# A change to a kernel

A Trainium2 kernel in raw Bass. Each change is traced through the code before it is run; then its result is given, and at the end why.

## The inputs

From the reference program:

~~~python
kernel_name = 'mk_decoder_preln_d1_seqx_r4_e64f81'
~~~

The reference program's inputs, by name, type and shape:

~~~text
x: float32 [8, 256, 512]
ctx_2048: float32 [8, 256, 512]
L0_attn_Wq: float32 [512, 512]
L0_attn_Wk: float32 [512, 128]
L0_attn_Wv: float32 [512, 128]
L0_attn_Wo: float32 [512, 512]
L0_xattn_ssm_kernel: float32 [32, 512]
L0_xattn_D: float32 [32]
L0_ffn_w_gate: float32 [2048, 512]
L0_ffn_w_up: float32 [2048, 512]
L0_ffn_w_down: float32 [512, 2048]
L0_ffn_subln_weight: float32 [2048]
~~~

## The kernel

This version passes the check below. Parts that the changes do not touch are left out, as marked.

~~~python
from contextlib import ExitStack
import concourse.bass as bass
from concourse import mybir
ALU = mybir.AluOpType
ACT = mybir.ActivationFunctionType
AX = mybir.AxisListType
BF16 = mybir.dt.bfloat16
F32 = mybir.dt.float32
F32R = mybir.dt.float32r
I32 = mybir.dt.int32
P = 128
B, T, C = 8, 256, 512
TT = T // P
CK = C // P
HKV, G, DH = 4, 4, 32
HQ = HKV * G
NV = TT * HKV
H2, HD = 32, 8
L = C
LB = L // P
PAIRS = HD * (HD + 1) // 2
WIDE = 64
CW = HD + HD // 2
SHIFTS = 3
EW = CW
KROW = 640
FF = 2048
NT = B * TT
WCH = 12
PIECES = WCH * FF // C
LN_EPS, RMS_EPS, SUB_EPS, Q_EPS = 1e-5, 1.1920929e-07, 1e-6, 1e-5
RSQRT_GUESS = float(0x5F3759DF)
MAGIC = 12582912.0
class Signal:
    def __init__(self, sem, per):
        self.sem, self.per = sem, per
    def at(self, turn, n):
        return turn * self.per + n
def wait(eng, signal, turn, n):
    eng.wait_ge(signal.sem, signal.at(turn, n))
def apart(eng):
    eng.nop(nofuse=True)
def some(n):
    return not isinstance(n, int) or n > 0
def spread(ap, n):
    return ap[:, :, None].broadcast_to([ap.shape[0], ap.shape[1], n])
def attention(nc, ctx, m, x, xt, ctxt, wq, wv, wo, ssm, dskip, wall, krows):
    def sb(name, shape, dt=F32):
        return ctx.enter_context(nc.sbuf_tensor(name, shape, dt))
    def sig(name, per=1):
        return Signal(ctx.enter_context(nc.semaphore(name)), per)
    NH = HKV + HQ
# ... lines 53 to 77 left out
    SB, MB, OB, TB = m.ps[:, 0:2, :], m.ps[:, 2:4, :], m.ps[:, 4:6, :], m.ps[:, 6:8, :]
# ... lines 79 to 101 left out
    def score(n):
        return n // 2 % HKV, n % 2, n // (2 * HKV)
# ... lines 104 to 106 left out
        def next_rows(i):
            wait(sp, s_q, i, 2)
            sp.dma_start(xt_s, xt[bass.ds(i + 1, 1)].rearrange("o p k t -> (o p) k t")).then_inc(d_xt.sem, 16)
        def spread_q(i):
            wait(sp, s_qhi, i, 2)
            wait(sp, s_qlo, i, 2)
            for kv in range(HKV):
                for row in range(4):
                    sp.dma_start(qx[row * DH:(row + 1) * DH, kv, :], qpart[row % 2][kv * DH:(kv + 1) * DH, :]
                                 ).then_inc(d_qx[kv].sem, 16)
# ... lines 117 to 158 left out
    def _(pe):
        def column_sums(bank, w, done):
            for k in range(CK):
                mm = pe.matmul(bank, m.ones[:], w[:, k, :], start=(k == 0), stop=(k == CK - 1))
            mm.then_inc(done.sem, 1)
        def v(i, t, rows=xt_s):
            if t == 0 and rows is xt_s:
# ... lines 166 to 171 left out
            if t == TT - 1:
                mm.then_inc(s_v.sem, 1)
        def q(i, t, k, rows=xt_s):
            mm = pe.matmul(MB[:, t, :], rows[:, k, t * P:(t + 1) * P], wq_s[:, k, :],
                           start=(k == 0), stop=(k == CK - 1))
            if k == CK - 1:
                mm.then_inc(s_q.sem, 1)
        def q_transpose(i, after=True):
            wait(pe, s_klo, i, 1)
            for t in range(TT):
                wait(pe, s_qn, i, t + 1)
                if after and t == 0:
                    wait(pe, s_q2e, i - 2, 1)
                for k in range(CK):
                    mm = pe.transpose(TB[:, t, k * P:(k + 1) * P], qn[:, t, k * P:(k + 1) * P], m.ident[:])
                mm.then_inc(s_qt.sem, 1)
        def k_transpose(i):
            for kv in range(HKV):
                for t in range(TT):
                    mm = pe.transpose(MB[:, kv // 2, (kv % 2 * TT + t) * P:(kv % 2 * TT + t + 1) * P],
                                      kparts[:, t * HKV + kv, :, :, :].rearrange("p a b d -> p (a b d)"), m.ident[:])
                if kv % 2 == 1:
                    mm.then_inc(s_kt.sem, 1)
        def scores(i, n):
            kv, s, gp = score(n)
# ... lines 197 to 204 left out
        def q2_transpose(i, t, has_next=True):
# ... lines 206 to 212 left out
            for k in range(CK):
                mm = pe.transpose(TB[:, t, k * P:(k + 1) * P], xn2[:, t, k * P:(k + 1) * P], m.ident[:])
            mm.then_inc(s_q2t.sem, 1)
        def sum_weights(i, gp, has_prev):
            wait(pe, s_ps, i, HKV * (gp + 1))
            if gp == 0 and has_prev:
                wait(pe, s_x1, i - 1, 2)
            for kv in range(HKV):
                mm = pe.matmul(weight_bank[gp][kv * DH:(kv + 1) * DH, :], m.ones[:, 0:DH], pts[:, (gp * HKV + kv) % 6, :],
                               start=True, stop=True)
            mm.then_inc(s_den.sem, 1)
        def sum_values(i, gp, s, has_prev):
            if s == 0:
# ... lines 226 to 233 left out
            if s == TT - 1:
                mm.then_inc(s_pv.sem, 1)
        def project(i, k):
            wait(pe, s_y, i, max(k, 1))
            for t in range(TT):
                mm = pe.matmul(OB[:, t, :], yt[:, k, t * P:(t + 1) * P], wo_s[:, k, :],
                               start=(k == 0), stop=(k == CK - 1))
                if k == CK - 1:
                    mm.then_inc(s_wo.sem, 1)
        def turn(i, has_prev=True, has_next=True):
            scores(i, 0)
            scores(i, 1)
            for t in range(TT):
                if has_next:
                    v(i + 1, t)
                scores(i, 2 + t)
            for n in range(TT * CK):
                if has_next:
                    q(i + 1, n // CK, n % CK)
                if n == 6:
                    sum_weights(i, 0, has_prev)
                scores(i, 4 + n)
            scores(i, 12)
            sum_values(i, 0, 0, has_prev)
            scores(i, 13)
            sum_values(i, 0, 1, has_prev)
            scores(i, 14)
            if has_prev:
                q2_transpose(i - 1, 0, has_next)
            scores(i, 15)
            for s in range(TT):
                sum_values(i, 1, s, has_prev)
            sum_weights(i, 1, has_prev)
            if has_next:
                q_transpose(i + 1, after=has_prev)
            if not has_prev:
                pe.wait_ge(d_wo.sem, 16)
            for k in range(2):
                project(i, k)
            if has_next:
                k_transpose(i + 1)
            else:
                pe.wait_ge(c_sum.sem, 1)
                pe.matmul(MB[:, 0, 0:3], m.ones[:], wsum[:], start=True, stop=True).then_inc(c_tot.sem, 1)
            if has_prev:
                q2_transpose(i - 1, 1, has_next)
            for k in range(2, CK):
                project(i, k)
# ... lines 282 to 294 left out
        q_transpose(0, after=False)
# ... lines 296 to 311 left out
    def _(act):
        v = TB[:, 0, 0:TT * P]
        def k_square(i):
            wait(act, s_v, i, 1)
            act.activation(sq[:, :, 0:P], v.rearrange("p (t n) -> p t n", t=TT), ACT.Square).then_inc(s_sq.sem, 1)
        def k_high(i):
            act.copy(kparts[:, :, 0, :, :].bitcast(F32R),
                     v.rearrange("p (n d) -> p n d", d=DH)[:, :, None, :].broadcast_to([P, NV, 2, DH])
                     ).then_inc(s_khi.sem, 1)
        def v_copy(i, first=False):
            if not first:
                wait(act, s_vo, i - 1, 1)
            act.copy(vn.rearrange("p t n -> p (t n)"), v).then_inc(s_vn.sem, 1)
        def q_square(i, t):
            wait(act, s_q, i, t + 1)
            act.activation(sq[:, t, P:P + C], MB[:, t, :], ACT.Square).then_inc(s_sq.sem, 1)
        def qk_out(i):
            def q_high(t):
                wait(act, s_qt, i, t + 1)
                act.copy(qpart[0].rearrange("p (g t) -> p g t", g=G)[:, :, t * P:(t + 1) * P].bitcast(F32R),
                         TB[:, t, :].rearrange("p (k t) -> p k t", k=CK)).then_inc(s_qhi.sem, 1)
# ... lines 333 to 338 left out
        def exponential(i, n):
            kv, s, gp = score(n)
            if n == 0:
                wait(act, s_ks, i, 1)
            wait(act, s_sc, i, n + 1)
            c = s * HKV + kv
            act.activation(pt[:, s, kv, gp * C:(gp + 1) * C], SB[:, n % 2, :],
                           ACT.Exp, scale=kscale[:, c:c + 1]).then_inc(s_e.sem, 1)
        def q2_out(i, t):
            wait(act, s_q2t, i, t + 1)
            act.copy(m.qo.rearrange("p l b n -> p l (b n)")[:, :, bass.ds(i * T + t * P, P)],
                     TB[:, t, :].rearrange("p (k t) -> p k t", k=CK)).then_inc(s_q2e.sem, 1)
# ... lines 351 to 359 left out
        def weight_sums(i):
            for r in range(2):
                act.wait_ge(d_ws[r].sem, i * 16)
                act.activation(wst[:, r, :], wst[:, r, :], ACT.Abs,
                               accum_out=m.wabs[:, bass.ds((i - 1) * 2 + r, 1)]).then_inc(s_abs.sem, 1)
        def turn(i, has_prev=True, has_next=True):
            for n in range(3):
                exponential(i, n)
            if has_next:
                if has_prev:
                    wait(act, s_sso, i - 1, 2)
                k_square(i + 1)
            exponential(i, 3)
            if has_next:
                k_high(i + 1)
            exponential(i, 4)
            if has_next:
                v_copy(i + 1)
            for n in range(5, 8):
                exponential(i, n)
            if has_next:
                q_square(i + 1, 0)
            for n in range(8, 11):
                exponential(i, n)
            if has_next:
                q_square(i + 1, 1)
            for n in range(11, 16):
                exponential(i, n)
            if has_prev:
                q2_out(i - 1, 0)
            if has_next:
                qk_out(i + 1)
            if has_prev:
                q2_out(i - 1, 1)
            if has_next and has_prev:
                weight_sums(i)
            project(i, has_prev)
# ... lines 397 to 410 left out
    def _(dve):
        def row(i, t):
            return m.x[:, bass.ds(t * B + i, 1), :].rearrange("p o c -> p (o c)")
        def layer_norm_stats(i, stats, mv, ve, bn, agg, var):
            apart(dve)
            for t in range(TT):
                nc.vector.bn_stats(stats[:, t, :], row(i, t)).then_inc(bn.sem, 1)
            for t in range(TT):
                wait(dve, bn, i, t + 1)
                apart(dve)
                nc.vector.bn_aggr(mv[:, t, :], stats[:, t, :]).then_inc(agg.sem, 1)
            wait(dve, agg, i, 2)
            nc.vector.tensor_scalar(ve[:], mv[:, :, 1], LN_EPS, None, ALU.add).then_inc(var.sem, 1)
        def rows_var(i, first=False):
            if not first:
                wait(dve, s_rs1, i - 1, 1)
            layer_norm_stats(i, stats, mv, ve1, s_bn1, s_mv1, s_ve1)
            nc.vector.tensor_scalar(ev1[:], mv[:, :, 1], LN_EPS, RMS_EPS, ALU.add, ALU.mult).then_inc(s_ev1.sem, 1)
        def centre(w, sums, summed, done):
            dve.wait_ge(summed.sem, 1)
            nc.vector.scalar_tensor_tensor(w, sums, -1.0 / C, w, ALU.mult, ALU.add).then_inc(done.sem, 1)
        def k_low(i):
            wait(dve, s_khi, i, 1)
            wait(dve, s_vn, i, 1)
            nc.vector.tensor_tensor(kparts[:, :, 1, :, :].bitcast(F32R),
                                    TB[:, 0, 0:TT * P].rearrange("p (n d) -> p n d", d=DH)[:, :, None, :]
                                    .broadcast_to([P, NV, 2, DH]),
                                    kparts[:, :, 0, :, :], ALU.subtract).then_inc(s_klo.sem, 1)
        def qk_sums(i, t, after=False):
            wait(dve, s_sq, i, t + 2)
            if after:
                wait(dve, s_q2e, i - 3, 2)
            nc.vector.tensor_reduce(ssq[:, t, :], sq[:, t, :].rearrange("p (n d) -> p n d", d=DH),
                                    AX.X, ALU.add).then_inc(s_ssq.sem, 1)
        def qk_norms(i):
            wait(dve, s_ssq, i, 2)
# ... lines 447 to 455 left out
            for k in range(3):
# ... lines 457 to 460 left out
                wait(dve, s_nr, i, 3 * k + 4)
                nc.vector.scalar_tensor_tensor(rqk[:], nt, 1.5, rqk[:], ALU.add, ALU.mult).then_inc(s_nr.sem, 1)
        def q_normalise(i):
            wait(dve, s_nr, i, 11)
            for t in range(TT):
                nc.vector.tensor_tensor(qn[:, t, :].rearrange("p (h d) -> p h d", d=DH),
                                        MB[:, t, :].rearrange("p (h d) -> p h d", d=DH),
                                        spread(rqk[:, t, HKV:NH], DH), ALU.mult
                                        ).then_inc(s_qn.sem, 1)
        def k_scales(i, first=False):
            if not first:
                wait(dve, s_e, i - 1, 16)
            nc.vector.tensor_scalar(kscale.rearrange("p (t k) -> p t k", t=TT), rqk[:, :, 0:HKV], 1.0, None, ALU.mult).then_inc(s_ks.sem, 1)
        def q_low(i):
            for t in range(TT):
                low, high = (qp.rearrange("p (g t) -> p g t", g=G)[:, :, t * P:(t + 1) * P]
                             for qp in (qpart[1], qpart[0]))
                wait(dve, s_qhi, i, t + 1)
                nc.vector.tensor_tensor(low.bitcast(F32R), TB[:, t, :].rearrange("p (k t) -> p k t", k=CK), high,
                                        ALU.subtract).then_inc(s_qlo.sem, 1)
        y = yt.rearrange("p g t -> p (g t)")
        pieces = ((0, 0, C), (1, 0, C // 2), (1, C // 2, C))
        def invert_sums(i, n):
            gp, a, b = pieces[n]
            wait(dve, s_den, i, gp + 1)
            nc.vector.reciprocal(y[:, gp * C + a:gp * C + b], weight_bank[gp][:, a:b]).then_inc(s_rd.sem, 1)
        def outputs(i, n):
            gp, a, b = pieces[n]
            wait(dve, s_pv, i, gp + 1)
            wait(dve, s_rd, i, n + 1)
            nc.vector.tensor_tensor(y[:, gp * C + a:gp * C + b], value_bank[gp][:, a:b], y[:, gp * C + a:gp * C + b],
                                    ALU.mult).then_inc(s_y.sem, 1)
        def residual(i):
            wait(dve, s_sso, i, 2)
            nc.vector.tensor_scalar(ve3[:], sso[:], 1.0 / C, RMS_EPS, ALU.mult, ALU.add).then_inc(s_ve3.sem, 1)
            wait(dve, s_ro, i, 1)
            for t in range(TT):
                nc.vector.scalar_tensor_tensor(row(i, t), OB[:, t, :], ro[:, t:t + 1], row(i, t),
                                               ALU.mult, ALU.add).then_inc(s_x1.sem, 1)
            wait(dve, s_x1, i, 2)
            layer_norm_stats(i, stats2, mv2, ve4, s_bn2, s_mv2, s_ve4)
        def residual_norm(i):
            wait(dve, s_rs4, i, 1)
            for t in range(TT):
                nc.vector.tensor_scalar(xn2[:, t, :], row(i, t), mv2[:, t, 0:1], rs4[:, t:t + 1],
                                        ALU.subtract, ALU.mult).then_inc(s_xn2.sem, 1)
        def weight_sums():
            dve.wait_ge(s_abs.sem, WCH)
            nc.vector.tensor_reduce(wsum[:], m.wabs.rearrange("p (w k) -> p w k", w=3), AX.X, ALU.add
                                    ).then_inc(c_sum.sem, 1)
        def weight_means():
            dve.wait_ge(c_tot.sem, 1)
            nc.vector.tensor_scalar(m.wmean[:], MB[:, 0, 0:3], 1.0 / (FF * C), Q_EPS, ALU.mult, ALU.max
                                    ).then_inc(c_mean.sem, 1)
            dve.wait_ge(c_mean.sem, 1)
            nc.vector.reciprocal(wrec[:], m.wmean[:]).then_inc(c_scale.sem, 1)
            dve.wait_ge(c_scale.sem, 1)
            nc.vector.tensor_copy(m.wscale.rearrange("p (w k) -> p w k", w=3), spread(wrec[:], PIECES // 3))
        def turn(i, has_prev=True, has_next=True, more=True, older=True):
            if has_prev:
                residual(i - 1)
            if has_next:
                k_low(i + 1)
            if has_prev:
                residual_norm(i - 1)
            if has_next:
                qk_sums(i + 1, 0, after=older)
                invert_sums(i, 0)
                qk_sums(i + 1, 1)
                qk_norms(i + 1)
                q_normalise(i + 1)
            else:
                weight_sums()
                invert_sums(i, 0)
            outputs(i, 0)
            if has_next:
                q_low(i + 1)
            for n in (1, 2):
                invert_sums(i, n)
                outputs(i, n)
            if has_next:
                k_scales(i + 1)
            else:
                weight_means()
            if more:
                rows_var(i + 2)
        nc.vector.memset(half[:], -0.5).then_inc(c_half.sem, 1)
        nc.vector.memset(m.ones[:], 1.0).then_inc(c_ones.sem, 1)
        nc.vector.memset(m.magic[:, 0:1], MAGIC).then_inc(c_ones.sem, 1)
        nc.vector.memset(m.magic[:, 1:2], -MAGIC).then_inc(c_ones.sem, 1)
        nc.vector.memset(kp[:, 0:P - 1], 0.0).then_inc(c_pad.sem, 1)
        nc.vector.memset(kp[:, P - 1 + L:KROW], 0.0).then_inc(c_pad.sem, 1)
# ... lines 553 to 568 left out
        dve.wait_ge(d_k.sem, 32)
        nc.vector.tensor_tensor(kp[:, P - 1:P], kp[:, P - 1:P], dk[:], ALU.add).then_inc(c_kp.sem, 1)
        dve.wait_ge(d_x.sem, TT * 16)
        turn(0, has_prev=False, older=False)
# ... lines 573 to 580 left out
    def _(pool):
        def power(out, var, signal_in, signal_out, i):
            wait(pool, signal_in, i, 1)
            nc.gpsimd.tensor_tensor(out[:], var[:], half[:], ALU.pow).then_inc(signal_out.sem, 1)
        def values(i, first=False):
            wait(pool, s_vn, i, 1)
            if not first:
                wait(pool, s_pv, i - 1, 2)
            wait(pool, s_rs1, i, 1)
            apart(pool)
            nc.gpsimd.tensor_tensor(vo[:], vn[:], spread(rs1[:], P), ALU.mult).then_inc(s_vo.sem, 1)
        def add_weights(i, n, has_prev):
            gp, kv = n // HKV, n % HKV
            wait(pool, s_e, i, 2 * (n + 1))
            if n == 6:
                wait(pool, s_den, i, 1)
            elif n == 0 and has_prev:
                wait(pool, s_den, i - 1, 2)
            nc.gpsimd.tensor_tensor(pts[:, n % 6, :], pt[:, 0, kv, gp * C:(gp + 1) * C],
                                    pt[:, 1, kv, gp * C:(gp + 1) * C], ALU.add).then_inc(s_ps.sem, 1)
        def turn(i, has_prev=True, has_next=True):
            if has_prev:
                power(ro, ve3, s_ve3, s_ro, i - 1)
            add_weights(i, 0, has_prev)
            if has_prev:
                power(rs4, ve4, s_ve4, s_rs4, i - 1)
            for n in range(1, 2 * HKV):
                add_weights(i, n, has_prev)
            if has_next:
                power(rs1, ve1, s_ve1, s_rs1, i + 1)
                values(i + 1)
        nc.gpsimd.memset(m.ident[:], 0.0).then_inc(c_ident.sem, 1)
        pool.wait_ge(c_ident.sem, 1)
        nc.gpsimd.affine_select(out=m.ident[:], in_=m.ident[:], compare_op=ALU.not_equal, fill=1.0, base=0,
# ... lines 615 to 629 left out
def load_toeplitz(eng, m, krows, h, r):
    eng.dma_start(m.toep[r][:], bass.AP(krows.tensor, h * KROW, [[1, P], [1, L]])).then_inc(m.d_toep[r].sem, 16)
def load_context(eng, m, ctxt, h, r):
    eng.dma_start(m.ctx[r].rearrange("p n d -> p (n d)"), ctxt[bass.ds(h, 1)].rearrange("o p n -> (o p) n")
                  ).then_inc(m.d_ctx[r].sem, 16)
def window(t, at, *dims):
    return bass.AP(t.tensor, t.offset + at, [t.ap[0], *[list(d) for d in dims]])
def context_products(nc, m, r, first):
    c, kv = m.ctx[r][:], m.kv[r].rearrange("p l (b s) -> p (l b) s", s=PAIRS)
    n = HD // 2 - first
    whole = nc.gpsimd.tensor_tensor(window(kv, first, (PAIRS, LB * B), (1, n), (HD // 2, HD)),
                                    window(c, 0, (CW, LB * B), (0, n), (1, HD)),
                                    window(c, first, (CW, LB * B), (1, n), (1, HD)), ALU.mult)
    if first == 0:
        whole.then_inc(m.s_sq.sem, 1)
    return nc.gpsimd.tensor_tensor(kv[:, :, HD * HD // 2:PAIRS], c[:, :, 0:HD // 2], c[:, :, HD // 2:HD], ALU.mult)
def convolutions(pe, m, r):
    for lb in range(LB):
        for d in range(lb + 1):
            mm = pe.matmul(m.ps[:, LB * r + lb, :].rearrange("p (b s) -> p b s", s=WIDE)[:, :, 0:PAIRS],
                           m.toep[r][:, d * P:(d + 1) * P],
                           m.kv[r][:, lb - d, :].rearrange("p (b s) -> p b s", s=PAIRS),
                           start=(d == 0), stop=(d == lb))
    return mm
def convolve(nc, ctx, m, ctxt, wall, krows):
    def sb(name, shape, dt=F32):
        return ctx.enter_context(nc.sbuf_tensor(name, shape, dt))
    def sig(name, per=1):
        return Signal(ctx.enter_context(nc.semaphore(name)), per)
    NB = LB * B
# ... lines 660 to 670 left out
    PR, H = H2 // 2, HD // 2
    def sums(r):
        return m.ps[:, LB * r:LB * (r + 1), :].rearrange("p l (b s) -> p (l b) s", s=WIDE)
# ... lines 674 to 683 left out
    def add_up(dve, h, r):
        dve.wait_ge(s_z1.sem, h + 1)
        dve.wait_ge(s_z2.sem, h + 1)
        apart(dve)
        nc.vector.tensor_reduce(qo[:, :, bass.ds(h * HD, HD)], z[r][:], AX.X, ALU.add).then_inc(s_red.sem, 1)
    def sync(sp):
        def toeplitz(i, r):
            sp.wait_ge(m.s_conv.sem, 2 * i + r - 1)
            load_toeplitz(sp, m, krows, 2 * i + r, r)
        def context(i, r):
            sp.wait_ge(m.s_kv.sem, 2 * i + r - 1)
            sp.wait_ge(s_sq.sem, 2 * i + r - 1)
            load_context(sp, m, ctxt, 2 * i + r, r)
        def weights(i, s, first=False):
            if not first:
                sp.wait_ge(s_tern.sem, 3 * i + s - 2)
            sp.dma_start(wst[:, s, :], wall[bass.ds(3 * i + s, 1)].rearrange("o p n -> (o p) n")
                         ).then_inc(d_wc[s].sem, 16)
        for s in range(3):
            weights(0, s, first=True)
        with sp.Fori(1, PR - 1) as i:
            toeplitz(i, 0)
            context(i + 1, 0)
            toeplitz(i, 1)
            weights(i, 0)
            weights(i, 1)
            context(i + 1, 1)
            weights(i, 2)
        for r in range(2):
            toeplitz(PR - 1, r)
        for s in range(3):
            weights(PR - 1, s)
    def gpsimd(pool):
        def multiply_shifted(h, r, first=False):
            pool.wait_ge(s_ys.sem, h + 1)
            pool.wait_ge(s_qd.sem, h + 1)
            if not first:
                pool.wait_ge(s_red.sem, h - 1)
            nc.gpsimd.tensor_tensor(z[r][:, :, :, HD - SHIFTS:HD].rearrange("p n j s -> p n s j"),
                                    window(ys[r][:], SHIFTS - 1, (SHIFTS * EW, NB), (EW - 1, SHIFTS), (1, HD)),
                                    window(qd[r][:], HD - 1, (2 * HD, NB), (-1, SHIFTS), (1, HD)), ALU.mult
                                    ).then_inc(s_z2.sem, 1)
        def turn(i, r, first=False):
            h = 2 * i + r
            pool.wait_ge(m.s_conv.sem, h - 1)
            pool.wait_ge(m.d_ctx[r].sem, 16 * (i + 1))
            context_products(nc, m, r, 1).then_inc(m.s_kv.sem, 1)
            multiply_shifted(h - 2, r, first)
        for r in range(2):
            turn(1, r, first=True)
        with pool.Fori(2, PR) as i:
            for r in range(2):
                turn(i, r)
        for r in range(2):
            multiply_shifted(H2 - 2 + r, r)
    def tensor(pe):
        def conv(h, r, heads_loaded):
            pe.wait_ge(m.d_toep[r].sem, heads_loaded * 16)
            pe.wait_ge(m.s_kv.sem, h + 1)
            pe.wait_ge(s_sq.sem, h + 1)
            convolutions(pe, m, r).then_inc(m.s_conv.sem, 1)
        conv(1, 1, 1)
        with pe.Fori(1, PR) as i:
            for r in range(2):
                pe.wait_ge(s_z1.sem, 2 * i + r - 1)
                conv(2 * i + r, r, i + 1)
    def scalar(act):
        def empty(h, r, first=False):
            act.wait_ge(m.s_conv.sem, h + 1)
            if not first:
                act.wait_ge(s_z2.sem, h - 1)
            y = sums(r)[:, :, 0:H * HD].rearrange("p n (i d) -> p n d i", d=H)[:, :, 1:H, :]
            act.copy(ys[r][:, :, :, SHIFTS:SHIFTS + HD], y)
            act.copy(ys[r][:, :, :, 0:SHIFTS], y[:, :, :, HD - SHIFTS:HD]).then_inc(s_ys.sem, 1)
        def squares(h, r, loads):
            act.wait_ge(m.d_ctx[r].sem, loads * 16)
            act.activation(window(m.kv[r].rearrange("p l n -> p (l n)"), 0, (PAIRS, NB), (H, HD)),
                           m.ctx[r][:, :, 0:HD], ACT.Square).then_inc(s_sq.sem, 1)
        def double(h, r, first=False):
            if not first:
                act.wait_ge(s_z1.sem, h - 1)
                act.wait_ge(s_z2.sem, h - 1)
            act.copy(qd[r][:], qo[:, :, bass.ds(h * HD, HD)][:, :, None, :].broadcast_to([P, NB, 2, HD])
                     ).then_inc(s_qd.sem, 1)
        def ternary(i, s):
            n = 3 * i + s
            act.wait_ge(d_wc[s].sem, (i + 1) * 16)
            apart(act)
            act.activation(wst[:, s, :], wst[:, s, :], ACT.Identity, bias=m.magic[:, 0:1],
                           scale=m.wscale[:, bass.ds(n, 1)]).then_inc(s_rnd.sem, 1)
            act.wait_ge(s_rnd.sem, n + 1)
            apart(act)
            act.activation(wt[:, bass.ds(n, 1), :].rearrange("p o n -> p (o n)"),
                           wst[:, s, :], ACT.Sign, bias=m.magic[:, 1:2]).then_inc(s_tern.sem, 1)
        def turn(i, first=False):
            for r in range(2):
                empty(2 * i + r, r, first)
                squares(2 * i + r + 2, r, i + 2)
                ternary(i, 2 * r)
                double(2 * i + r + 2, r)
                if r == 0:
                    ternary(i, 1)
        for r in range(2):
            double(r, r, first=True)
        turn(0, first=True)
        with act.Fori(1, PR - 1) as i:
            turn(i)
        for r in range(2):
            empty(H2 - 2 + r, r)
        for s in range(3):
            ternary(PR - 1, s)
    def vector(dve):
        multiply(dve, 0, 0)
        multiply(dve, 1, 1)
        add_up(dve, 0, 0)
        with dve.Fori(1, PR - 1) as i:
            for r in range(2):
                dve.wait_ge(s_red.sem, 2 * i + r - 1)
                multiply(dve, 2 * i + r, r)
                add_up(dve, 2 * i + r - 1, 1 - r)
    return sync, tensor, scalar, vector, gpsimd, multiply, add_up
def ffn(nc, ctx, m, g, out, multiply, add_up):
    def sb(name, shape, dt=F32):
        return ctx.enter_context(nc.sbuf_tensor(name, shape, dt))
    def two(name, shape, dt=F32):
        return [sb(f"{name}{r}", shape, dt) for r in range(2)]
    def sig(name, per=1):
        return Signal(ctx.enter_context(nc.semaphore("f_" + name)), per)
    IC = FF // C
    FK = FF // P
    gate_w, up_w = m.wt[:, 0:4, :], m.wt[:, 4:8, :]
    down_w = m.wt[:, 8:12, :].rearrange("p a (b n) -> p (a b) n", n=C)
# ... lines 816 to 819 left out
    identb = sb("identb", [P, P], BF16)
# ... lines 821 to 830 left out
    act_w = [m.big[:, 0:FF], m.big[:, FF:2 * FF]]
    act32 = m.big[:, 2 * FF:3 * FF]
    act8 = [y.bitcast(BF16)[:, 0:FF] for y in ys]
    act8t = two("act8t", [P, FK, P], BF16)
    mb4 = sb("mb4", [P, IC])
    cc, sm, var, r4, cr, mb, bm, rb, qs = (sb(n, [P, 1]) for n in (
        "cc", "sm", "var", "r4", "cr", "mb", "bm", "rb", "qs"))
    fd = two("fd", [P, 1])
    ot = two("ot", [P, C])
    GB, UB, TB, DB = m.ps[:, 0:2, :], m.ps[:, 2:4, :], m.ps[:, 4, :], m.ps[:, 7, :]
    xn = m.ps[:, 5, :]
    tbb = TB.bitcast(BF16)
    first_banks, first_rows = [GB[:, 0, :], GB[:, 1, :]], UB[:, 0, :].bitcast(BF16)
    d_g, c_ident, c_half, c_w3 = (sig(n) for n in ("g_in", "ident", "half", "w3"))
    s_turned, s_x2, s_bn, s_mv, s_ve, s_rs, s_xn = (sig(n) for n in (
        "turned", "x2", "bn", "mv", "ve", "rs", "xn"))
    s_mx, s_cl, s_rc, s_s127, s_cx, s_cx2, s_cf = (sig(n) for n in ("mx", "cl", "rc", "s127", "cx", "cx2", "cf"))
    s_x32, s_xq, s_xqt, s_xqe = (sig(n) for n in ("x32", "xq", "xqt", "xqe"))
    s_g, s_u, s_rl, s_r2, s_a, s_as, s_w, s_mb4 = (sig(n, IC) for n in ("g", "u", "rl", "r2", "a", "as", "w", "mb4"))
    s_sm, s_cc, s_var, s_r4, s_mb, s_cr, s_bm, s_rb, s_qs, s_fd = (sig(n) for n in (
        "sm", "cc", "var", "r4", "mb", "cr", "bm", "rb", "qs", "fd"))
    s_a32, s_a8, s_dn, s_fin = (sig(n) for n in ("a32", "a8", "dn", "fin"))
    d_a8t, d_xqt = ([sig(f"d_{n}{r}") for r in range(2)] for n in ("a8t", "xqt"))
    d_place = sig("d_place", 16)
    d_o = [sig("d_o0"), sig("d_o1")]
    outv = out.rearrange("b (t p) c -> (b t) p c", p=P)
    def schedule(turn, fori):
        turn(0, 0, after=False, last=False)
        turn(1, 1, last=False)
        turn(2, 0, pair=1, final_first=False)
        turn(3, 1, pair=1)
        turn(4, 0, pair=2)
        turn(5, 1, pair=2, stores=1)
        with fori(3, NT // 2 - 1) as i:
            for r in range(2):
                turn(2 * i + r, r, pair=i, stores=i - 2 + r)
        turn(NT - 2, 0, pair=NT // 2 - 1, stores=NT // 2 - 3, rows=False)
        turn(NT - 1, 1, pair=NT // 2 - 1, stores=NT // 2 - 2, rows=False, more=False)
    def sync(sp):
        def place(t, half=0):
            sp.dma_start(conv_part[:], qo[:, :, bass.ds(t * T - half * (B * T - P), P)]).then_inc(d_place.sem, 16)
        def place_next(t, half=0):
            wait(sp, s_turned, t - 1, 1)
            place(t, half)
        def store(t, r, half=0):
            wait(sp, s_fin, t, 1)
            sp.dma_start(outv[bass.ds(t * TT - half * (NT - 1), 1)].rearrange("o p c -> (o p) c"), ot[r][:]
                         ).then_inc(d_o[r].sem, 16)
        def turn_act(t, r):
            wait(sp, s_a8, t, 1)
            apart(sp)
            sp.dma_start(act8t[r][:], act8[r], transpose=True).then_inc(d_a8t[r].sem, 16)
        def turn_rows(t, r, first=False):
            if not first:
                wait(sp, s_u, t - 2, IC)
                apart(sp)
            wait(sp, s_xq, t, 1)
            apart(sp)
            sp.dma_start(xqt[r][:], xq[r][:], transpose=True).then_inc(d_xqt[r].sem, 16)
        sp.wait_ge(m.s_red.sem, H2 // 2)
        place(2)
        sp.wait_ge(m.s_tern.sem, PIECES)
        sp.dma_start(gb[:], g.rearrange("(o n) -> o n", o=1).broadcast_to([P, FF])).then_inc(d_g.sem, 16)
        place_next(3)
        turn_rows(1, 1, first=True)
# ... lines 896 to 906 left out
        place_next(B, 1)
        turn_act(3, 1)
        turn_rows(6, 0)
        store(2, 0)
        with sp.Fori(3, 5) as i:
            for r in range(2):
                place_next(2 * i + r + 3, 1)
                turn_act(2 * i + r - 2, r)
                turn_rows(2 * i + r + 1, 1 - r)
                store(2 * i + r - 3, 1 - r)
        place_next(13, 1)
        turn_act(8, 0)
        turn_rows(11, 1)
        store(7, 1)
        for t in range(11, NT - 1):
            if t + 3 < NT:
                place_next(t + 3, 1)
            turn_act(t - 2, t % 2)
            turn_rows(t + 1, (t + 1) % 2)
            store(t - 3, (t + 1) % 2, 1)
        for t in range(NT - 3, NT):
            turn_act(t, t % 2)
            store(t - 1, (t - 1) % 2, 1)
        store(NT - 1, 1, 1)
        for r in range(2):
            sp.wait_ge(d_o[r].sem, 16 * NT // 2)
    def tensor(pe):
        def turn_conv_part(t, part=conv_part, bank=TB):
            if part is conv_part:
                wait(pe, d_place, t - 2, 16)
                wait(pe, s_x2, t - 1, 1)
            for k in range(LB):
                mm = pe.transpose(bank[:, k * P:(k + 1) * P], part[:, k, :], m.ident[:])
            mm.then_inc(s_turned.sem, 1)
        def turn_first_rows():
            wait(pe, s_xq, 0, 1)
            for k in range(CK):
                mm = pe.transpose(first_rows[:, k * P:(k + 1) * P], xq[0][:, k * P:(k + 1) * P], identb[:])
            mm.then_inc(s_xqt.sem, 1)
        def down(t, r, turned, first=False):
            pe.wait_ge(d_a8t[r].sem, turned * 16)
            if first:
                pe.wait_ge(m.s_tern.sem, PIECES)
            else:
                wait(pe, s_fin, t - 1, 1)
            for k in range(FK):
                mm = pe.matmul(DB, act8t[r][:, k, :], down_w[:, k, :], start=(k == 0), stop=(k == FK - 1))
            mm.then_inc(s_dn.sem, 1)
        def turn(t, r, after=True, last=True, rows=True, more=True, pair=0, stores=0, final_first=True):
            if after:
                pe.wait_ge(d_xqt[r].sem, (pair + r) * 16)
            else:
                wait(pe, s_xqe, t, 1)
            for n in range(IC):
                if n >= 2:
                    wait(pe, s_a, t, n - 1)
                elif after:
                    wait(pe, s_a, t - 1, n + 3)
                for bank, wt, s in ((GB, gate_w, s_g), (UB, up_w, s_u)):
                    for k in range(CK):
                        mm = pe.matmul(bank[:, n % 2, :], xqt[r][:, k, :], wt[:, k, n * C:(n + 1) * C],
                                       start=(k == 0), stop=(k == CK - 1))
                    mm.then_inc(s.sem, 1)
                if n == 0 and rows:
                    turn_conv_part(t + 2)
            if last:
                down(t - 2, r, pair, first=not final_first)
        pe.wait_ge(m.s_red.sem, H2 // 2)
        pe.wait_ge(m.s_z1.sem, H2 - 1)
        for t in range(2):
            turn_conv_part(t, qo[:, :, t * T:t * T + P], first_banks[t])
        pe.wait_ge(c_ident.sem, 2)
        turn_first_rows()
        pe.wait_ge(m.s_tern.sem, PIECES * 2 // 3)
        schedule(turn, pe.Fori)
        for t in (NT - 2, NT - 1):
            down(t, t % 2, NT // 2)
    def scalar(act):
        def relu(t, n):
            wait(act, s_g, t, n + 1)
            act.activation(rl[n % 2][:], GB[:, n % 2, :], ACT.Relu).then_inc(s_rl.sem, 1)
            wait(act, s_rl, t, n + 1)
            act.activation(r2[n % 2][:], rl[n % 2][:], ACT.Square).then_inc(s_r2.sem, 1)
        def square(t, n, after=True):
            wait(act, s_a, t, n + 1)
            if n >= 1:
                wait(act, s_as, t, n)
            elif after:
                wait(act, s_as, t - 1, IC)
                wait(act, s_sm, t - 1, 1)
            act.activation(asq[:], a[n % 2][:], ACT.Square, accum_out=ss[:, n:n + 1]).then_inc(s_as.sem, 1)
        def first_rows_out():
            wait(act, s_xqt, 0, 1)
            act.copy(xqt[0].rearrange("p k t -> p (k t)"), first_rows[:, 0:C]).then_inc(s_xqe.sem, 1)
        def rows_scaled(t):
            wait(act, s_s127, t, 1)
            wait(act, s_xq, t - 1, 1)
            act.activation(xq32, xn, ACT.Identity, bias=m.magic[:, 0:1], scale=s127[:]).then_inc(s_x32.sem, 1)
        def quantise(t, r):
            wait(act, s_qs, t, 1)
            act.activation(act32, act_w[r], ACT.Identity, bias=m.magic[:, 0:1], scale=qs[:]).then_inc(s_a32.sem, 1)
        def turn(t, r, after=True, last=True, rows=True, more=True, pair=0, stores=0, final_first=True):
            relu(t, 0)
            if after:
                square(t - 1, 3)
            relu(t, 1)
            if more:
                rows_scaled(t + 1)
            relu(t, 2)
            square(t, 0, after)
            square(t, 1)
            relu(t, 3)
            if after:
                quantise(t - 1, 1 - r)
            square(t, 2)
        first_rows_out()
        schedule(turn, act.Fori)
        square(NT - 1, 3)
        quantise(NT - 1, 1)
    def vector(dve):
        def row(t):
            return m.x[:, bass.ds(t, 1), :].rearrange("p o c -> p (o c)")
        def rows_x2(t, bank=TB):
            wait(dve, s_turned, t, 1)
            nc.vector.tensor_tensor(row(t), bank, row(t), ALU.add).then_inc(s_x2.sem, 1)
        def rows_stats(t):
            wait(dve, s_x2, t, 1)
            apart(dve)
            nc.vector.bn_stats(st[:], row(t)).then_inc(s_bn.sem, 1)
        def rows_mean(t):
            wait(dve, s_bn, t, 1)
            apart(dve)
            nc.vector.bn_aggr(mv[:], st[:]).then_inc(s_mv.sem, 1)
        def rows_var(t):
            wait(dve, s_mv, t, 1)
            nc.vector.tensor_scalar(ve[:], mv[:, 1:2], LN_EPS, None, ALU.add).then_inc(s_ve.sem, 1)
        def rows_norm(t, first=False):
            wait(dve, s_rs, t, 1)
            if not first:
                wait(dve, s_x32, t - 1, 1)
            nc.vector.tensor_scalar(xn, row(t), mv[:, 0:1], rs[:], ALU.subtract, ALU.mult).then_inc(s_xn.sem, 1)
        def rows_greatest(t):
            wait(dve, s_xn, t, 1)
            nc.vector.tensor_reduce(mx[:], xn, AX.X, ALU.max, apply_absolute_value=True).then_inc(s_mx.sem, 1)
# ... lines 1051 to 1062 left out
        def first_rows_int():
            wait(dve, s_s127, 0, 1)
            nc.vector.tensor_scalar(xq32, xn, s127[:], MAGIC, ALU.mult, ALU.add).then_inc(s_x32.sem, 1)
            wait(dve, s_x32, 0, 1)
            nc.vector.tensor_scalar(xq[0][:], xq32, -MAGIC, None, ALU.add).then_inc(s_xq.sem, 1)
        def chunk(t, n, after=True):
            wait(dve, s_r2, t, n + 1)
            wait(dve, s_u, t, n + 1)
            if n >= 2 or after:
                tp, np_ = (t, n - 1) if n >= 2 else (t - 1, n - 1 + IC)
                wait(dve, s_as, tp, np_)
                wait(dve, s_w, tp, np_)
            nc.vector.tensor_tensor(a[n % 2][:], UB[:, n % 2, :], r2[n % 2][:], ALU.mult).then_inc(s_a.sem, 1)
        def greatest(t, n, r):
            wait(dve, s_w, t, n + 1)
            nc.vector.tensor_reduce(mb4[:, n:n + 1], act_w[r][:, n * C:(n + 1) * C], AX.X, ALU.max,
                                    apply_absolute_value=True).then_inc(s_mb4.sem, 1)
        def scale(t, r):
            cf = cf_all[:, bass.ds(t, 1)]
            wait(dve, s_as, t, IC)
            nc.vector.tensor_reduce(sm[:], ss[:], AX.X, ALU.add).then_inc(s_sm.sem, 1)
            nc.vector.tensor_scalar(cc[:], cf, cf, 1.0 / FF, ALU.mult, ALU.mult).then_inc(s_cc.sem, 1)
            wait(dve, s_cc, t, 1)
            wait(dve, s_sm, t, 1)
            nc.vector.tensor_scalar(var[:], sm[:], cc[:], SUB_EPS, ALU.mult, ALU.add).then_inc(s_var.sem, 1)
            wait(dve, s_mb4, t, IC)
            nc.vector.tensor_reduce(mb[:], mb4[:], AX.X, ALU.max).then_inc(s_mb.sem, 1)
        def scale_b(t, r):
            cf = cf_all[:, bass.ds(t, 1)]
            wait(dve, s_r4, t, 1)
            nc.vector.tensor_scalar(cr[:], r4[:], cf, None, ALU.mult).then_inc(s_cr.sem, 1)
            wait(dve, s_mb, t, 1)
            wait(dve, s_cr, t, 1)
            nc.vector.tensor_scalar(bm[:], mb[:], cr[:], Q_EPS, ALU.mult, ALU.max).then_inc(s_bm.sem, 1)
            wait(dve, s_bm, t, 1)
            nc.vector.reciprocal(rb[:], bm[:]).then_inc(s_rb.sem, 1)
            wait(dve, s_rb, t, 1)
            nc.vector.tensor_scalar(qs[:], rb[:], cr[:], 127.0, ALU.mult, ALU.mult).then_inc(s_qs.sem, 1)
            nc.vector.tensor_scalar(fd[r][:], bm[:], m.wmean[:, 2:3], 1.0 / 127.0, ALU.mult, ALU.mult
                                    ).then_inc(s_fd.sem, 1)
        def final(t, r, stores):
            wait(dve, s_dn, t, 1)
            wait(dve, s_fd, t, 1)
            if some(stores):
                dve.wait_ge(d_o[r].sem, stores * 16)
            nc.vector.scalar_tensor_tensor(ot[r][:], DB, fd[r][:], row(t), ALU.mult, ALU.add).then_inc(s_fin.sem, 1)
        def turn(t, r, after=True, last=True, rows=True, more=True, pair=0, stores=0, final_first=True):
            chunk(t, 0, after)
            if last and final_first:
                final(t - 3, 1 - r, stores)
            if not after:
                rows_norm(t + 1)
                rows_greatest(t + 1)
                rows_scale(t + 1)
            if rows:
                rows_x2(t + 2)
            if after:
                greatest(t - 1, 3, 1 - r)
            if rows:
                rows_stats(t + 2)
            chunk(t, 1, after)
            if after:
                scale(t - 1, 1 - r)
            if rows:
                rows_mean(t + 2)
                rows_var(t + 2)
            if after:
                wait(dve, s_mb, t - 1, 1)
            greatest(t, 0, r)
            if after:
                scale_b(t - 1, 1 - r)
            chunk(t, 2)
            greatest(t, 1, r)
            if rows:
                rows_norm(t + 2)
            chunk(t, 3)
            if rows:
                rows_greatest(t + 2)
                rows_scale(t + 2)
            greatest(t, 2, r)
# ... lines 1143 to 1156 left out
        add_up(dve, even, 0)
        rows_norm(0, first=True)
        rows_greatest(0)
        rows_scale(0)
        first_rows_int()
        rows_x2(1, first_banks[1])
        rows_stats(1)
        add_up(dve, odd, 1)
        rows_mean(1)
        rows_var(1)
        schedule(turn, dve.Fori)
        greatest(NT - 1, 3, 1)
        scale(NT - 1, 1)
        final(NT - 3, 1, NT // 2 - 2)
        scale_b(NT - 1, 1)
        for t in (NT - 2, NT - 1):
            final(t, t % 2, NT // 2 - 1)
    def gpsimd(pool):
        def power(out, var, ready, done, t):
            wait(pool, ready, t, 1)
            nc.gpsimd.tensor_tensor(out[:], var[:], half[:], ALU.pow).then_inc(done.sem, 1)
        def weigh(t, n, r):
            wait(pool, s_a, t, n + 1)
            nc.gpsimd.tensor_tensor(act_w[r][:, n * C:(n + 1) * C], a[n % 2][:], gb[:, n * C:(n + 1) * C], ALU.mult
                                    ).then_inc(s_w.sem, 1)
        def integers(t, r, after=True):
            wait(pool, s_a32, t, 1)
            if after:
                wait(pool, s_dn, t - 2, 1)
            apart(pool)
            nc.gpsimd.tensor_scalar(act8[r][:], act32, 1.0, -MAGIC, ALU.mult, ALU.add).then_inc(s_a8.sem, 1)
        def rows_integers(t, r, stored):
            wait(pool, s_x32, t, 1)
            if some(stored):
                pool.wait_ge(d_xqt[r].sem, stored * 16)
            apart(pool)
            nc.gpsimd.tensor_scalar(xq[r][:], xq32, 1.0, -MAGIC, ALU.mult, ALU.add).then_inc(s_xq.sem, 1)
        def turn(t, r, after=True, last=True, rows=True, more=True, pair=0, stores=0, final_first=True):
            weigh(t, 0, r)
            weigh(t, 1, r)
            if after:
                power(r4, var, s_var, s_r4, t - 1)
            if more:
                rows_integers(t + 1, 1 - r, pair)
            if rows:
                power(rs, ve, s_ve, s_rs, t + 2)
            weigh(t, 2, r)
            weigh(t, 3, r)
            if after:
                integers(t - 1, 1 - r, after=last and final_first)
        nc.gpsimd.memset(identb[:], 0.0).then_inc(c_ident.sem, 1)
        pool.wait_ge(c_ident.sem, 1)
        nc.gpsimd.affine_select(out=identb[:], in_=identb[:], compare_op=ALU.not_equal, fill=1.0, base=0,
                                pattern=[[-1, P]], channel_multiplier=1).then_inc(c_ident.sem, 1)
        pool.wait_ge(c_half.sem, 1)
        power(rs, ve, s_ve, s_rs, 0)
        power(rs, ve, s_ve, s_rs, 1)
        pool.wait_ge(d_g.sem, 16)
        schedule(turn, pool.Fori)
        power(r4, var, s_var, s_r4, NT - 1)
        integers(NT - 1, 1)
    return sync, tensor, scalar, vector, gpsimd
class Memory:
    pass
def decoder_layer(nc, x, xt, ctxt, wq, wv, wo, ssm, dskip, wall, g, out):
    krows = nc.dram_tensor("krows", (H2, KROW), F32, kind="Internal").ap()
    with ExitStack() as ctx:
        def sb(name, shape, dt=F32):
            return ctx.enter_context(nc.sbuf_tensor(name, shape, dt))
        m = Memory()
        m.x = sb("x_all", [P, NT, C])
        m.qo = sb("qo", [P, LB, B, T])
        m.big = sb("big", [P, 8192])[:]
        m.ident, m.ones = sb("ident", [P, P]), sb("ones", [P, P])
        m.magic = sb("magic", [P, 2])
        m.wabs, m.wscale, m.wmean = sb("wabs", [P, WCH]), sb("wscale", [P, PIECES]), sb("wmean", [P, 3])
        m.ps = ctx.enter_context(nc.psum_tensor("ps", [P, 8, 512], F32))
# ... lines 1234 to 1236 left out
        m.d_ctx = [Signal(ctx.enter_context(nc.semaphore(f"d_ctx{r}")), 16) for r in range(2)]
        m.d_toep = [Signal(ctx.enter_context(nc.semaphore(f"d_toep{r}")), 16) for r in range(2)]
        m.s_kv, m.s_sq, m.s_conv = (Signal(ctx.enter_context(nc.semaphore(n)), 1) for n in ("s_kv", "s_csq", "s_conv"))
        with ExitStack() as stage:
            m.wst = stage.enter_context(nc.sbuf_tensor("wst", [P, 2, FF], F32))
# ... lines 1242 to 1249 left out
        def _(sp):
            conv_sync(sp)
            ffn_sync(sp)
        @block.tensor
        def _(pe):
            conv_tensor(pe)
            ffn_tensor(pe)
        @block.scalar
        def _(act):
            conv_scalar(act)
            ffn_scalar(act)
        @block.vector
        def _(dve):
            conv_vector(dve)
            ffn_vector(dve)
        @block.gpsimd
        def _(pool):
            conv_gpsimd(pool)
            ffn_gpsimd(pool)
def kernel(**inputs):
# ... lines 1270 to 1288 left out
    aps = [nc.dram_tensor(f"in_{k}", v.shape, mybir.dt.from_np(v.dtype), kind="ExternalInput").ap()
           for k, v in arrays.items()]
    out = nc.dram_tensor("out_y", (B, T, C), F32, kind="ExternalOutput").ap()
# ... lines 1292 to 1295 left out
~~~

## The check

Each version is built for the chip and then run in the instruction-level simulator with its race detector on. The run must end, and the outputs must be finite and agree with the reference within bounds. A version can fail by a data race, a semaphore race, a deadlock, NaN or inf, wrong values, a read of memory that it has not written, or a refusal by the build. The simulator fills memory that was never written with NaN and refuses most reads of bytes that still belong to an earlier tile. The race detector takes semaphore waits and drains, with what follows from them, as order. Queue order serves between TensorE's matmuls and transposes, except in the row-tile case below; on another engine it does not order a compute instruction's write after an earlier compute instruction's read, whatever the distance. It also counts as data races, when nothing orders them, two engines on one PSUM bank and 32-partition quadrant, reads included; two matmuls from different row tiles of one tiling mode into one bank and quadrant; and two Pool instructions in which different Q7 cores both read or both write the same 16 partitions, the cores being counted from each operand's start partition. A wait on an engine's compute instruction covers its earlier compute instructions. Most reads of SBUF or PSUM bytes last written under another tensor's name are refused, padding included.

## Change 1, to the kernel above

~~~diff
--- before.py
+++ after.py
@@ -852,6 +852,9 @@
     s_a32, s_a8, s_dn, s_fin = (sig(n) for n in ("a32", "a8", "dn", "fin"))
     d_a8t, d_xqt = ([sig(f"d_{n}{r}") for r in range(2)] for n in ("a8t", "xqt"))
     d_place = sig("d_place", 16)
+    s_half, s_turned14, s_out14, s_scaled15, s_int_act, s_int_pool, s_turned15, s_even15, s_odd15 = (
+        sig(n) for n in ("half14", "turned14", "out14", "scaled15", "int_act", "int_pool", "turned15", "even15",
+                         "odd15"))
     d_o = [sig("d_o0"), sig("d_o1")]
     outv = out.rearrange("b (t p) c -> (b t) p c", p=P)
     def schedule(turn, fori):
@@ -866,6 +869,12 @@
                 turn(2 * i + r, r, pair=i, stores=i - 2 + r)
         turn(NT - 2, 0, pair=NT // 2 - 1, stores=NT // 2 - 3, rows=False)
         turn(NT - 1, 1, pair=NT // 2 - 1, stores=NT // 2 - 2, rows=False, more=False)
+    turned_a, turned_b = m.ps[:, 4, :].bitcast(BF16), m.ps[:, 6, :].bitcast(BF16)
+    turned_14 = [turned_a, turned_b]
+    turned_c, turned_d = m.ps[:, 5, :].bitcast(BF16), m.ps[:, 3, :].bitcast(BF16)
+    turned_15 = [turned_c[:, 0:C], turned_c[:, C:2 * C], turned_d[:, 0:C], turned_d[:, C:2 * C]]
+    last_bank = m.ps[:, 0, :]
+    HF = FF // 2
     def sync(sp):
         def place(t, half=0):
             sp.dma_start(conv_part[:], qo[:, :, bass.ds(t * T - half * (B * T - P), P)]).then_inc(d_place.sem, 16)
@@ -924,10 +933,9 @@
             turn_act(t - 2, t % 2)
             turn_rows(t + 1, (t + 1) % 2)
             store(t - 3, (t + 1) % 2, 1)
-        for t in range(NT - 3, NT):
-            turn_act(t, t % 2)
-            store(t - 1, (t - 1) % 2, 1)
-        store(NT - 1, 1, 1)
+        turn_act(NT - 3, 1)
+        for t in range(NT - 4, NT):
+            store(t, t % 2, 1)
         for r in range(2):
             sp.wait_ge(d_o[r].sem, 16 * NT // 2)
     def tensor(pe):
@@ -979,8 +987,34 @@
         turn_first_rows()
         pe.wait_ge(m.s_tern.sem, PIECES * 2 // 3)
         schedule(turn, pe.Fori)
-        for t in (NT - 2, NT - 1):
-            down(t, t % 2, NT // 2)
+        for h in range(2):
+            pe.wait_ge(s_half.sem, h + 1)
+            for k in range(FK // 2):
+                mm = pe.transpose(turned_14[h][:, k * P:(k + 1) * P], act8[0][:, h * HF + k * P:h * HF + (k + 1) * P],
+                                  identb[:])
+            mm.then_inc(s_turned14.sem, 1)
+        def last_turned(n):
+            pe.wait_ge(s_int_act.sem if n % 2 == 0 else s_int_pool.sem, n // 2 + 1)
+            for k in range(CK):
+                mm = pe.transpose(turned_15[n][:, k * P:(k + 1) * P], act8[1][:, n * C + k * P:n * C + (k + 1) * P],
+                                  identb[:])
+            mm.then_inc(s_turned15.sem, 1)
+        def last_down(bank, acts, n, done, count):
+            pe.wait_ge(done.sem, count)
+            for k in range(n * CK, (n + 1) * CK):
+                mm = pe.matmul(bank, acts[:, k, :], down_w[:, k, :], start=(k == 0), stop=(k == FK - 1))
+            return mm
+        wait(pe, s_fin, NT - 3, 1)
+        for n in range(3):
+            last_down(DB, act8t[0], n, s_out14, n // 2 + 1)
+        last_turned(0)
+        last_turned(1)
+        last_down(DB, act8t[0], 3, s_out14, 2).then_inc(s_dn.sem, 1)
+        last_turned(2)
+        last_turned(3)
+        for n in range(IC):
+            mm = last_down(last_bank, act8t[1], n, s_even15 if n % 2 == 0 else s_odd15, n // 2 + 1)
+        mm.then_inc(s_dn.sem, 1)
     def scalar(act):
         def relu(t, n):
             wait(act, s_g, t, n + 1)
@@ -1022,7 +1056,18 @@
         first_rows_out()
         schedule(turn, act.Fori)
         square(NT - 1, 3)
-        quantise(NT - 1, 1)
+        for h in range(2):
+            act.wait_ge(s_turned14.sem, h + 1)
+            act.copy(act8t[0][:, h * FK // 2:(h + 1) * FK // 2, :].rearrange("p k t -> p (k t)"), turned_14[h]
+                     ).then_inc(s_out14.sem, 1)
+        for n in (0, 2):
+            act.wait_ge(s_scaled15.sem, n + 1)
+            act.activation(act8[1][:, n * C:(n + 1) * C], act32[:, n * C:(n + 1) * C], ACT.Identity,
+                           bias=m.magic[:, 1:2]).then_inc(s_int_act.sem, 1)
+        for n in (1, 3):
+            act.wait_ge(s_turned15.sem, n + 1)
+            act.copy(act8t[1][:, n * CK:(n + 1) * CK, :].rearrange("p k t -> p (k t)"), turned_15[n]
+                     ).then_inc(s_odd15.sem, 1)
     def vector(dve):
         def row(t):
             return m.x[:, bass.ds(t, 1), :].rearrange("p o c -> p (o c)")
@@ -1100,12 +1145,12 @@
             nc.vector.tensor_scalar(qs[:], rb[:], cr[:], 127.0, ALU.mult, ALU.mult).then_inc(s_qs.sem, 1)
             nc.vector.tensor_scalar(fd[r][:], bm[:], m.wmean[:, 2:3], 1.0 / 127.0, ALU.mult, ALU.mult
                                     ).then_inc(s_fd.sem, 1)
-        def final(t, r, stores):
+        def final(t, r, stores, bank=DB):
             wait(dve, s_dn, t, 1)
             wait(dve, s_fd, t, 1)
             if some(stores):
                 dve.wait_ge(d_o[r].sem, stores * 16)
-            nc.vector.scalar_tensor_tensor(ot[r][:], DB, fd[r][:], row(t), ALU.mult, ALU.add).then_inc(s_fin.sem, 1)
+            nc.vector.scalar_tensor_tensor(ot[r][:], bank, fd[r][:], row(t), ALU.mult, ALU.add).then_inc(s_fin.sem, 1)
         def turn(t, r, after=True, last=True, rows=True, more=True, pair=0, stores=0, final_first=True):
             chunk(t, 0, after)
             if last and final_first:
@@ -1169,8 +1214,17 @@
         scale(NT - 1, 1)
         final(NT - 3, 1, NT // 2 - 2)
         scale_b(NT - 1, 1)
-        for t in (NT - 2, NT - 1):
-            final(t, t % 2, NT // 2 - 1)
+        dve.wait_ge(s_half.sem, 2)
+        dve.wait_ge(s_qs.sem, NT)
+        for n in range(IC):
+            nc.vector.tensor_scalar(act32[:, n * C:(n + 1) * C], act_w[1][:, n * C:(n + 1) * C], qs[:], MAGIC,
+                                    ALU.mult, ALU.add).then_inc(s_scaled15.sem, 1)
+        for n in (0, 2):
+            dve.wait_ge(s_turned15.sem, n + 1)
+            nc.vector.tensor_copy(act8t[1][:, n * CK:(n + 1) * CK, :].rearrange("p k t -> p (k t)"), turned_15[n]
+                                  ).then_inc(s_even15.sem, 1)
+        final(NT - 2, 0, NT // 2 - 1)
+        final(NT - 1, 1, NT // 2 - 1, last_bank)
     def gpsimd(pool):
         def power(out, var, ready, done, t):
             wait(pool, ready, t, 1)
@@ -1202,7 +1256,7 @@
                 power(rs, ve, s_ve, s_rs, t + 2)
             weigh(t, 2, r)
             weigh(t, 3, r)
-            if after:
+            if after and more:
                 integers(t - 1, 1 - r, after=last and final_first)
         nc.gpsimd.memset(identb[:], 0.0).then_inc(c_ident.sem, 1)
         pool.wait_ge(c_ident.sem, 1)
@@ -1213,8 +1267,17 @@
         power(rs, ve, s_ve, s_rs, 1)
         pool.wait_ge(d_g.sem, 16)
         schedule(turn, pool.Fori)
+        def integers_of(r, a, b, done):
+            nc.gpsimd.tensor_scalar(act8[r][:, a:b], act32[:, a:b], 1.0, -MAGIC, ALU.mult, ALU.add
+                                    ).then_inc(done.sem, 1)
+        wait(pool, s_a32, NT - 2, 1)
+        wait(pool, s_dn, NT - 4, 1)
+        integers_of(0, 0, HF, s_half)
+        integers_of(0, HF, FF, s_half)
         power(r4, var, s_var, s_r4, NT - 1)
-        integers(NT - 1, 1)
+        for n in (1, 3):
+            pool.wait_ge(s_scaled15.sem, n + 1)
+            integers_of(1, n * C, (n + 1) * C, s_int_pool)
     return sync, tensor, scalar, vector, gpsimd
 class Memory:
     pass
~~~

### Trace

1. The hunks, in order (NT = 16, IC = 4, CK = 4, FK = 16, HF = 1024).
- Nine new semaphores, `s_half` to `s_odd15`, each with `per` 1.
- New PSUM views: `turned_14` in banks 4 and 6 as bf16; `turned_15[0]`, `[1]` in bank 5, `[2]`, `[3]` in bank 3; `last_bank` is bank 0.
- sync: `turn_act(14)` and `turn_act(15)` go; stores 12 to 15 follow `turn_act(13, 1)`.
- tensor: `down(14)` and `down(15)` give way to PE transposes of `act8` and to `last_down` into `DB` (bank 7) and bank 0.
- scalar: `quantise(15)` goes; copies into `act8t[0]` and `act8t[1]`, and writes of `act8[1]` chunks 0 and 2.
- vector: `final` takes `bank`; DVE writes `act32` for tile 15 and copies `turned_15[0]`, `[2]`.
- gpsimd: `integers(14)` leaves turn 15; `integers_of` writes `act8[0]` in halves and `act8[1]` chunks 1 and 3.

2. Shapes and operands. A bank is 2 KiB, so 1024 bf16 per partition. `turned_14[h]` takes 8 transposes of 128 columns, which fills the bank, and the copy writes 8 × 128 elements of `act8t[0]`. Each `turned_15[n]` is 512 bf16, or 1024 bytes, so two of them share one bank. Each transpose output starts on a multiple of 256 bytes with unit step and even length. The Trainium skill, "PSUM — Partial Sum Buffer", states that such a 2-byte transpose puts each element at its own address. ACT and DVE only read PSUM in the new lines, and Pool touches SBUF only. The semaphore total cannot be formed, since declarations are left out.

3. Removed waits in sync. Does `down(13)` still get its data? It waits `d_a8t[1] >= 7*16`, and `turn_act(13, 1)` remains. That needs `s_a8 >= 14`, and `integers(13)` runs in Pool turn 14, where `more` is true. `final(14)` waits `d_o[0] >= 112`, the stores of tiles 0, 2, ..., 12. `store(12)` needs only `s_fin >= 13`. `final(15)` waits `d_o[1] >= 112`, which ends with `store(13)`. The middle of `sync` is left out; the printed counts agree.

4. Pool halves of tile 14. `wait(pool, s_a32, NT - 2, 1)` is 15, raised by `quantise(14)` in ACT turn 15. Is the last DMA read of `act8[0]` finished? `wait(pool, s_dn, NT - 4, 1)` is 13, raised by `down(12)`, which waited on `d_a8t[0]`. The two `integers_of` calls write disjoint columns, with every operand starting at partition 0. The `apart(pool)` of `integers` is absent; it is a nop and carries no order.

5. Banks 4 and 6. The last reader of bank 4 is `rows_x2(15)` in DVE turn 13. PE turn 15 waits on `s_a` values raised by DVE `chunk` in turns 14 and 15, which cover it. Bank 6 has no printed user in `ffn`; the convolution stage's use of it ends before the `s_g` chain through ACT. ACT reads bank 4 after `s_turned14 >= 1` while PE may write bank 6, a different bank. The write of `act8t[0]` follows `down(12)`, an earlier PE instruction that the same wait covers.

6. `last_down` into `DB`. `wait(pe, s_fin, NT - 3, 1)` is 14, so `final(13)` has read bank 7. For n = 0, 1 the count is 1 (k 0 to 7, first half); for n = 2, 3 it is 2 (k 8 to 15). The transposes between n = 2 and n = 3 go to bank 5 and leave the written-bits of bank 7 alone. `s_dn` reaches 15 there and 16 at the end, which match `final(14)` and `final(15)`.

7. `act32`, `qs` and `act8[1]`. `dve.wait_ge(s_half.sem, 2)` puts the DVE write of `act32` after both Pool reads. `dve.wait_ge(s_qs.sem, NT)` orders the read of `qs`. `act_w[1]` is complete because `greatest(15, 3, 1)` waited `s_w >= 64`. Pool lost `wait(pool, s_dn, 13, 1)`; is the DMA read of `act8[1]` by `turn_act(13)` still ahead of the new write? Pool waits `s_scaled15 >= 2`, raised by DVE after `final(13)`, which waited `s_dn >= 14`, so the chain holds. ACT waits on `s_scaled15` as well.

8. Earlier users of banks 5, 3 and 0. Bank 5 is `xn`, last read by ACT `rows_scaled(15)` and DVE `rows_greatest(15)`. `last_turned(0)` waits `s_int_act >= 1`, which covers ACT directly and DVE through `s_scaled15`. The same chain covers `chunk(15, 3)` on bank 3 and `relu(15, 2)` on bank 0.

9. Bank 5, new accesses. PE runs `last_turned(0)`, writes bytes 0 to 1023 and raises `s_turned15` to 1. DVE passes `dve.wait_ge(s_turned15.sem, n + 1)` with n = 0 and reads `turned_15[0]` on all 128 partitions. PE goes on to `last_turned(1)`, which writes bytes 1024 to 2047 of bank 5. Does anything order that write with the DVE read?
- Its only wait is `s_int_pool >= 1`. That comes from Pool after `s_scaled15 >= 2`, raised by DVE instructions that precede the copy.
- The copy raises `s_even15`, on which PE first waits in the final `last_down` loop, after `last_turned(3)`.
- In the other direction the copy waits for 1, not 2.

Neither access is ordered before the other. The check counts two engines on one bank and quadrant as a race, whatever the columns. The same PSUM page reports a collision for disjoint columns of one bank too.

10. The same pattern repeats. ACT reads `turned_15[1]` after `s_turned15 >= 2` and has no wait on `s_even15`, so an ACT read and a DVE read share bank 5 unordered. In bank 3, DVE reads `turned_15[2]` at count 3 while `last_turned(3)` writes after only `s_int_pool >= 2`. ACT then reads `turned_15[3]` at count 4, unordered with that DVE read.

11. Could a deadlock come first? PE waits `s_half`, which needs only `s_a32 >= 15` and `s_dn >= 13`. `final(13)` follows `scale(15)`, which needs `s_as >= 64` from `square(NT - 1, 3)`; ACT issues that before its wait on `s_turned14`. `scale_b(15)` needs `s_r4 >= 16`, which Pool raises after the halves once `s_var >= 16`. `s_scaled15` then counts 1 to 4, `s_int_act` and `s_int_pool` reach 2, and `s_turned15` reaches 4. Every wait can be met, and each new semaphore has a single incrementing engine.

12. Weighing. Values, counts and write-after-read chains close in steps 3 to 8, and step 11 finds no cycle. The bank conflicts of steps 9 and 10 are missing order in the wait graph, so they do not depend on the schedule. The first to be met should be the DVE copy of `turned_15[0]` against the transposes of `last_turned(1)` in bank 5. A build refusal over the semaphore count is only possible and has no support in the printed lines. The forecast is a data race by PSUM bank conflict.

Verdict before the run: it fails with a data race (chance of passing: 4 in 100).

### Result

The version failed with a data race.

~~~text
PsumBankConflict: PSUM bank conflict (core 0): DVE READ(ps) and the earlier PE WRITE(ps) both use PSUM bank 5, partitions 0-31, and nothing orders them: the earlier instruction is PE instruction #1877 and engine DVE is only synchronized with PE instructions through #1873.
Prior Instruction I-2993 :  PE Matmult out=[dt.bfloat16@ps_set+6016:[[8192, 128], [1, 128]]] in=[dt.bfloat16@identb_set:[[128, 128], [1, 128]], dt.bfloat16@ys1_set+896:[[2304, 128], [1, 128]]] start_tensor_calc=True stop_tensor_calc=True is_transpose=True tile_size=(128, 128) tile_position=(0, 0)  update:S[f_turned15]++1
Current Instruction I-4536 : DVE TensorCopy wait:S[f_turned15]>=1 out=[dt.bfloat16@act8t1_set:[[2048, 128], [1, 512]]] in=[dt.bfloat16@ps_set+5120:[[8192, 128], [1, 512]]]  update:S[f_even15]++1
~~~

## Trying a fix

Steps 9 and 10 found this fault. PE #1877 is the last transpose of `last_turned(1)`, at 6016 in bank 5; the DVE copy at 5120 waits `f_turned15` >= 1, hence only through #1873. Bank 3 pairs alike. Each of the four pieces needs its own bank.

~~~diff
--- before.py
+++ after.py
@@ -872,6 +872,5 @@
     turned_a, turned_b = m.ps[:, 4, :].bitcast(BF16), m.ps[:, 6, :].bitcast(BF16)
     turned_14 = [turned_a, turned_b]
-    turned_c, turned_d = m.ps[:, 5, :].bitcast(BF16), m.ps[:, 3, :].bitcast(BF16)
-    turned_15 = [turned_c[:, 0:C], turned_c[:, C:2 * C], turned_d[:, 0:C], turned_d[:, C:2 * C]]
+    turned_15 = [m.ps[:, b, :].bitcast(BF16)[:, 0:C] for b in (5, 1, 3, 2)]
     last_bank = m.ps[:, 0, :]
     HF = FF // 2
~~~

Banks 5, 1, 3 and 2 each get one PE writer and one later reader, ordered by `s_turned15`. The new risk is an earlier reader: `relu(15, 3)` on bank 1 precedes `chunk(15, 3)` through `s_r2`, and `chunk(15, 2)` on bank 2 precedes `s_scaled15`, so both are covered. Counts, bytes and waits stay unchanged. A second race or wrong values behind left-out lines remains possible but unlikely. Chance of passing: 91 in 100.

The patched version passed the check.

The pass confirms that each piece in its own bank closes the conflict in the simulator; the patched version was not run on a chip. The patch cures the fault and keeps the waits and overlap of the change, at the price of two more banks, each half used. "Each of the four pieces needs its own bank" is too strong: a PE wait on `s_even15` before `last_turned(1)`, with matching waits for the other pairs, could also order them.

## Why change 1 failed

Order here goes by bank and quadrant, and disjoint columns do not help. The check states that rule, and the Trainium skill, "PSUM — Partial Sum Buffer", agrees: if the accesses overlap in time, a chip raises `PSUM_COLLISION` and the read can return wrong data (not run on a chip). Before the change these reads did not exist, since `turn_act` transposed tiles 14 and 15 by DMA, from SBUF to SBUF.

The trace in hindsight. Step 9 decided it, and its reasoning holds. The further conflicts of step 10, ACT against DVE in bank 5 and the repeat in bank 3, are not in the message, which names one pair; the patched version has none of them, as each chunk owns a bank. Step 3 rested on the left-out middle of `sync`, and step 5 on the left-out lines of the convolution for bank 6. The build accepted the nine new semaphores, which settles the doubt of steps 2 and 12. The pass of the patched version, which changes only the bank views of `turned_15`, supports the counts of steps 3, 6 and 11 in the simulator.

To carry over. When a change splits one PSUM bank into column ranges that TensorE fills in turn while ScalarE or VectorE empties them, check that each later write or second reader is ordered with the earlier read by bank and quadrant. A wait that covers only the range being read does not do that.
